# A change to a kernel

A Trainium2 kernel in raw Bass. Each change is traced through the code before it is run; then its result is given, and at the end why.

## The inputs

The reference program's inputs, by name, type and shape:

~~~text
x: float32 [16, 256, 256]
itok_B_0_6: int32 [16]
L0_cond_down_w: float32 [8, 256, 128]
L0_cond_down_b: float32 [8, 128]
L0_cond_up_w: float32 [8, 128, 256]
L0_cond_up_b: float32 [8, 256]
L0_cond_ln_g: float32 [8, 256]
L0_cond_ln_b: float32 [8, 256]
L0_ffn_gate_w: float32 [256, 8]
L0_ffn_gate_b: float32 [8]
L0_ffn_sh_w1: float32 [256, 1024]
L0_ffn_sh_b1: float32 [1024]
L0_ffn_sh_w2: float32 [1024, 256]
L0_ffn_sh_b2: float32 [256]
L0_ffn_ew1: float32 [8, 256, 1024]
L0_ffn_eb1: float32 [8, 1024]
L0_ffn_ew2: float32 [8, 1024, 256]
L0_ffn_eb2: float32 [8, 256]
~~~

## The kernel

This version passes the check below.

~~~python
import concourse.bass as bass
from concourse import mybir
from contextlib import ExitStack
F32 = mybir.dt.float32
F16 = mybir.dt.float16
I32 = mybir.dt.int32
U32 = mybir.dt.uint32
ALU = mybir.AluOpType
ACT = mybir.ActivationFunctionType
AX = mybir.AxisListType
ABSMAX = bass.bass_isa.ReduceOp.absmax
B, S, D = 16, 256, 256
NE, I = 8, 1024
P = 128
NT = B * S // P
TS = 256
NF = 2 * B * S // TS
NX = NF - 1 + NE
FULL = (2 * B * S - NE * (TS - 1)) // TS
SLOTS = NX * TS
EXPMASK = 0x7F800000
TINY = 1e-30
GR = 16
class Lane:
    def __init__(self, sem):
        self.sem, self.done, self.queue, self.passed = sem, 0, [], {}
    def wait(self, *tokens):
        for token in tokens:
            if token is None:
                continue
            sem, value = token
            if self.passed.get(id(sem), 0) < value:
                self.passed[id(sem)] = value
                self.queue.append(lambda eng, s=sem, v=value: eng.wait_ge(s, v))
    def do(self, make):
        self.done += 1
        self.queue.append(lambda eng, s=self.sem: make(eng).then_inc(s, 1))
        return (self.sem, self.done)
    def more(self, make):
        self.queue.append(lambda eng: make(eng))
    def dma(self, slot, make):
        slot[1] += 16
        self.queue.append(lambda eng, s=slot[0]: make(eng).then_inc(s, 16))
        return (slot[0], slot[1])
    def play(self, eng):
        for step in self.queue:
            step(eng)
def adaln_moe(nc, x, ids, wpack, vecs, gnb, gate_w, gate_b, w1, w2, b1, b2, out):
    ctx = ExitStack()
    with ctx:
        def sb(name, shape, dt):
            return ctx.enter_context(nc.sbuf_tensor(name, shape, dt))
        def sem(name):
            return ctx.enter_context(nc.semaphore(name))
        def slot(name):
            return [sem(name), 0]
        xs_d = nc.dram_tensor("xs_sorted", (SLOTS, D), F32, kind="Internal").ap()
        ys_d = nc.dram_tensor("ys_sorted", (SLOTS, D), F32, kind="Internal").ap()
        ws_d = nc.dram_tensor("w_split", (NE, 2, P, 2 * 2048), F16, kind="Internal").ap()
        prm_d = nc.dram_tensor("prm", (NE, P, 16), F32, kind="Internal").ap()
        pe, act, dve, pool, sp = (Lane(sem(n)) for n in ("pe_n", "act_n", "dve_n", "pool_n", "sp_n"))
        acc = sb("acc", [P, NT, D], F32)
        xl = sb("xl", [P, NT, D], F32)
        xTh = sb("xTh", [P, B, 2 * TS], F16)
        xTl = sb("xTl", [P, B, 2 * TS], F16)
        wsh = sb("wsh", [P, 2, 2, 2048], F16)
        wreg = sb("wreg", [P, 8192], F32)
        stage01 = sb("stage01", [P, 2, 2048], F32)
        ereg = sb("ereg", [P, 4096], F32)
        hf = sb("hf", [P, 4, 512], F32)
        hh = sb("hh", [P, 2, 2048], F16)
        hl = sb("hl", [P, 2, 2048], F16)
        b2s = sb("b2s", [P, D], F32)
        prm = sb("prm_t", [P, 3, 16], F32)
        prms = sb("prms", [P, 16], F32)
        prmw = sb("prmw", [P, 2, 16], F32)
        Lt = sb("Lt", [P, NT * NE], F32)
        zT = sb("zT", [P, 2, D], F32)
        ident = sb("ident", [P, P], F32)
        tri = sb("tri", [P, P], F32)
        ones = sb("ones", [P, P], F32)
        gw = sb("gw", [P, 2, NE], F32)
        gb = sb("gb", [P, NE], F32)
        gnb_t = sb("gnb_t", [P, 32], F32)
        b1t = sb("b1t", [P, NE + 1, 8], F32)
        mxs = sb("mxs", [P, NE + 3], F32)
        mxa = sb("mxa", [P, NE + 3], F32)
        sm = sb("sm", [P, 32], F32)
        idt = sb("idt", [1, B], I32)
        etab = sb("etab", [1, NX + 1], I32)
        st = sb("st", [P, 3, 2, 6], F32)
        mv = sb("mv", [P, 3, 2, 2], F32)
        rs = sb("rs", [P, 3, 5, 2], F32)
        wt = sb("wt", [P, 2, NT], F32)
        pos = sb("pos", [P, 2, NT], I32)
        stage = [stage01[:, 0, :], stage01[:, 1, :], ereg[:, 0:2048], ereg[:, 2048:4096]]
        xg = ereg[:, 0:1024].rearrange("p (s j d) -> p s j d", s=2, j=2)
        xgh = ereg[:, 1024:1536].bitcast(F16).rearrange("p (s n) -> p s n", s=2)
        xgl = ereg[:, 1536:2048].bitcast(F16).rearrange("p (s n) -> p s n", s=2)
        yo = ereg[:, 2048:3072].rearrange("p (s j d) -> p s j d", s=2, j=2)
        b2t = ereg[:, 3072:3840].rearrange("p (s d) -> p s d", s=3)
        def views(at, width, n):
            return [wreg[:, a:a + width] for a in range(at, at + n * width, width)]
        wpk = views(0, 513, 3)
        xT = views(1540, 512, 2)
        yb = views(2564, 512, 3)
        xlT = wreg[:, 4100:4612]
        row = views(4612, 3 * D, 2)
        vec = views(6148, 2 * D, 3)
        rt = views(0, 256, 3)
        small = views(768, 1024, 1)[0]
        we = wreg[:, :].bitcast(F16).rearrange("p (s m h n) -> p s m h n", s=2, m=2, h=2)
        hf16 = hf[:, :, :].rearrange("p a b -> p (a b)").bitcast(F16).rearrange("p (h n) -> p h n", h=2)
        yg = xl[:, :, :].rearrange("p (r two) d -> p r two d", two=2)
        H = [ctx.enter_context(nc.psum_tensor(f"H{i}", [P, 512], F32)) for i in range(4)]
        Y = [ctx.enter_context(nc.psum_tensor(f"Y{i}", [P, 512], F32)) for i in range(2)]
        T = [ctx.enter_context(nc.psum_tensor(f"T{i}", [P, 512], F32)) for i in range(2)]
        PG = (H[3], H[2])
        d_small, d_ids, d_zero, d_sc = slot("d_small"), slot("d_ids"), slot("d_zero"), slot("d_sc")
        d_x = [slot(f"d_x{i}") for i in range(B)]
        d_wp = [slot(f"d_wp{i}") for i in range(3)]
        d_row = [slot(f"d_row{i}") for i in range(2)]
        d_st = [slot(f"d_st{i}") for i in range(4)]
        d_ws = [slot(f"d_ws{i}") for i in range(7)]
        d_pw = [slot(f"d_pw{i}") for i in range(2)]
        d_w1 = [slot(f"d_w1{i}") for i in range(2)]
        d_w2 = [slot(f"d_w2{i}") for i in range(2)]
        d_xg = [slot(f"d_xg{i}") for i in range(2)]
        d_pr = [slot(f"d_pr{i}") for i in range(3)]
        d_ys = [slot(f"d_ys{i}") for i in range(2)]
        d_g = [slot(f"d_g{i}") for i in range(GR)]
        d_out = slot("d_out")
        t_zero = dve.do(lambda e: e.memset(xl[:, 24:32, :], 0.0))
        dve.do(lambda e: e.memset(prmw[:, :, :], 0.0))
        zrows = xl[:, 24:32, :].rearrange("p a n -> p (a n)")
        xs_v = xs_d[FULL * TS:SLOTS, :].rearrange("(p a) d -> p (a d)", p=P)
        n0 = (NX - FULL) * TS * D // P
        clears = list(range(0, n0, 2048))
        t_xs0 = [None]
        def clear_rows():
            if clears:
                a = clears.pop(0)
                n = min(2048, n0 - a)
                act.wait(t_zero)
                t_xs0[0] = act.dma(d_zero, lambda e: e.dma_start(xs_v[:, a:a + n], zrows[:, 0:n]))
        t_ids = sp.dma(d_ids, lambda e: e.dma_start(idt[:, :], ids.rearrange("(a b) -> a b", a=1)))
        t_x = [None] * B
        def load_x(b):
            t_x[b] = sp.dma(d_x[b], lambda e: e.dma_start(
                acc[:, 2 * b:2 * b + 2, :], x[b].rearrange("(j p) d -> p j d", p=P)))
        t_wp, t_row = [None] * B, [None] * B
        free_wp, free_row = [None] * 3, [None] * 2
        def load_adapter(b):
            sp.wait(free_wp[b % 3])
            def make(e):
                r = e.value_load(idt[0:1, b:b + 1], min_val=0, max_val=NE - 1)
                return e.dma_start(wpk[b % 3], wpack[bass.ds(r, 1), :, :].rearrange("a p n -> p (a n)"))
            t_wp[b] = sp.dma(d_wp[b % 3], make)
        def load_row(b):
            sp.wait(free_row[b % 2])
            def make(e):
                r = e.value_load(idt[0:1, b:b + 1], min_val=0, max_val=NE - 1)
                return e.dma_start(row[b % 2][0:1, :], vecs[bass.ds(r, 1), :])
            t_row[b] = sp.dma(d_row[b % 2], make)
        t_stage = {}
        free_stage = [(), (), (), ()]
        units = [(NE, 0), (NE, 1)] + [(e, m) for e in range(NE) for m in range(2)]
        def load_stage(u, by=sp):
            ex, m = units[u]
            by.wait(*free_stage[u % 4])
            src = w1[ex].rearrange("(k p) n -> p k n", p=P) if m == 0 else w2[ex].rearrange("(k p) n -> p k n", p=P)
            dst = stage[u % 4].rearrange("p (k n) -> p k n", k=2 if m == 0 else 8)
            t_stage[u] = by.dma(d_st[u % 4], lambda e: e.dma_start(dst, src))
        load_x(0)
        sp.wait(t_ids)
        load_adapter(0)
        load_row(0)
        for dst, src in ((gnb_t[:, :], gnb.rearrange("t e (a c) -> (t e a) c", c=32)),
                         (b1t[:, :, :], b1),
                         (gw[:, :, :], gate_w.rearrange("(k p) e -> p k e", p=P)),
                         (gb[:, :], gate_b.rearrange("(a e) -> a e", a=1).broadcast_to([P, NE])),
                         (b2s[:, :], b2[NE:NE + 1, :].broadcast_to([P, D]))):
            t_small = sp.dma(d_small, lambda e, d=dst, s=src: e.dma_start(d, s, allow_slow_non_contiguous=True))
        load_x(1)
        load_adapter(1)
        load_row(1)
        load_adapter(2)
        load_stage(0, act)
        load_x(2)
        load_stage(1, act)
        for b in range(3, 6):
            load_x(b)
        t_m = pool.do(lambda e: e.memset(ident[:, :], 0.0))
        t_m = pool.do(lambda e: e.memset(ones[:, :], 1.0))
        pool.wait(t_m)
        t_id = pool.do(lambda e: e.affine_select(out=ident[:, :], in_=ident[:, :], compare_op=ALU.not_equal,
                                                 fill=1.0, base=0, pattern=[[-1, P]], channel_multiplier=1))
        t_tri = pool.do(lambda e: e.affine_select(out=tri[:, :], in_=ones[:, :], compare_op=ALU.is_gt,
                                                  fill=0.0, base=0, pattern=[[1, P]], channel_multiplier=-1))
        XS, XI, XM = sm[:, 0:1], sm[:, 1:2], sm[:, 2:3]
        HI_, TMP, WI, HB = sm[:, 3:4], sm[:, 4:5], sm[:, 5:6], sm[:, 6:7]
        def d1(make):
            t = dve.do(make)
            dve.wait(t)
            return t
        def weave(*chains):
            chains = [list(c) for c in chains]
            last = [None] * len(chains)
            while any(chains):
                for i, c in enumerate(chains):
                    if c:
                        dve.wait(last[i])
                        last[i] = c.pop(0)()
            return last
        def v(make):
            return lambda: dve.do(make)
        def pow2_chain(src, inverse, scale):
            return [v(lambda e: e.tensor_scalar(TMP.bitcast(I32), src.bitcast(I32), EXPMASK, None, ALU.bitwise_and)),
                    v(lambda e: e.tensor_scalar(inverse, TMP, TINY, 2.0 ** -14, ALU.max, ALU.mult)),
                    v(lambda e: e.reciprocal(scale, inverse))]
        def pow2(src, inverse, scale):
            t, = weave(pow2_chain(src, inverse, scale))
            dve.wait(t)
            return t
        dve.wait(t_small)
        dve.do(lambda e: e.tensor_reduce(mxs[:, 0:NE + 1], b1t[:, :, :], AX.X, ALU.max, apply_absolute_value=True))
        dve.do(lambda e: e.memset(mxs[:, NE + 1:NE + 3], 0.0))
        dve.wait((dve.sem, dve.done))
        dve.do(lambda e: e.tensor_reduce(mxs[0:64, NE + 1:NE + 2], gnb_t[0:64, :], AX.X, ALU.max,
                                         apply_absolute_value=True))
        t_mxs = dve.do(lambda e: e.tensor_reduce(mxs[64:128, NE + 2:NE + 3], gnb_t[64:128, :], AX.X, ALU.max,
                                                 apply_absolute_value=True))
        pool.wait(t_mxs)
        t_mxa = pool.do(lambda e: e.partition_all_reduce(mxa[:, :], mxs[:, :], P, ABSMAX))
        dve.wait(t_mxa)
        d1(lambda e: e.tensor_scalar(XM, mxa[:, NE + 1:NE + 2], 16.0, mxa[:, NE + 2:NE + 3], ALU.mult, ALU.add))
        XN = sm[:, 7:8]
        bound = sm[:, 24:32].rearrange("p (u q) -> p u q", q=4)
        d1(lambda e: e.tensor_scalar(XN, mxa[:, NE + 1:NE + 2], mxa[:, NE + 2:NE + 3], 256.0, ALU.add, ALU.mult))
        t_xs = pow2(XM, XI, XS)
        dve.do(lambda e: e.tensor_copy(prms[:, 0:8], b1t[:, NE, :]))
        t_lo, t_prmw = {}, {}
        phase1_over = []
        t_junk = [None]
        def unit_max(u):
            part = sm[:, 16 + 4 * (u % 2):20 + 4 * (u % 2)]
            if u >= U1:
                unit_out_free(u)
            act.wait(t_stage[u])
            for q in range(4):
                to = H[1][:, :] if u < U1 else unit_dst(u)[:, 0, q * 512:(q + 1) * 512]
                if u < U1:
                    act.wait(t_junk[0])
                t = t_junk[0] = act.do(lambda e, q=q, to=to: e.activation(to, stage[u % 4][:, q * 512:(q + 1) * 512],
                                                              ACT.Abs, accum_out=part[:, q:q + 1]))
            pool.wait(t)
            t_bound[u] = pool.do(lambda e: e.partition_all_reduce(bound[:, u % 2, :], part, P, ABSMAX))
        UNIT_STEP = [0, 1, 3, 5, 7, 9, 11, 13, 15, 17, 18, 19]
        U1 = len(UNIT_STEP)
        def unit_out_free(u):
            if u >= U1:
                act.wait(*phase1_over)
            if u >= U1 + 4:
                act.wait(t_store[u - 4])
            elif 5 <= u < U1:
                act.wait(t_store[u - 3])
        def unit_dst(u):
            ex, m = units[u]
            if ex == NE:
                return wsh[:, m, :, :]
            if u < U1:
                return (hh[:, :, :], hl[:, :, :], hf16)[u % 3]
            return we[:, u % 4 // 2, u % 2, :, :]
        def unit_prm(u):
            ex, _ = units[u]
            return prms if ex == NE else prmw[:, ex % 2, :]
        def unit_scale(u):
            ex, m = units[u]
            pr = unit_prm(u)
            gm = sm[:, 8:9]
            scale = sm[:, 12 + u % 2:13 + u % 2]
            dve.wait(t_bound[u])
            if ex < NE and ex >= 2 and m == 0:
                dve.wait(t_pwst[ex - 2])
            steps = [v(lambda e: e.tensor_reduce(gm, bound[:, u % 2, :], AX.X, ALU.max))]
            if m == 0:
                if ex < NE:
                    steps.append(v(lambda e: e.tensor_copy(pr[:, 0:8], b1t[:, ex, :])))
                steps += pow2_chain(gm, WI, scale)
                steps += [v(lambda e: e.tensor_scalar(HB, gm, XN, mxa[:, ex:ex + 1], ALU.mult, ALU.add)),
                          v(lambda e: e.tensor_scalar(pr[:, 8:9], WI, XI, None, ALU.mult))]
                steps += pow2_chain(HB, HI_, pr[:, 9:10])
            else:
                steps += pow2_chain(gm, WI, scale)
                steps.append(v(lambda e: e.tensor_scalar(pr[:, 10:11], WI, HI_, None, ALU.mult)))
            done = steps[-1]
            def note():
                t_scale[u] = t_prmw[ex] = done()
                return t_scale[u]
            steps[-1] = note
            return steps
        def unit_high(u):
            hi = unit_dst(u)[:, 0, :]
            unit_out_free(u)
            act.wait(t_scale[u], t_stage[u])
            t_high[u] = act.do(lambda e: e.activation(hi, stage[u % 4], ACT.Copy, scale=sm[:, 12 + u % 2:13 + u % 2]))
        def unit_low(u):
            hi, lo = unit_dst(u)[:, 0, :], unit_dst(u)[:, 1, :]
            dve.wait(t_high[u])
            t_lo[u] = dve.do(lambda e: e.scalar_tensor_tensor(lo, stage[u % 4], sm[:, 12 + u % 2:13 + u % 2], hi,
                                                              ALU.mult, ALU.subtract))
            free_stage[u % 4] = (t_lo[u],)
            if u + 4 < len(units):
                load_stage(u + 4)
            if u >= 2:
                unit_store(u)
        t_store, t_pwst, t_bound, t_scale, t_high = {}, {}, {}, {}, {}
        def unit_store(u):
            ex, m = units[u]
            sp.wait(t_lo[u])
            t_store[u] = sp.dma(d_ws[4 + u % 3 if u < U1 else u % 4], lambda e: e.dma_start(
                ws_d[ex, m, :, :], unit_dst(u).rearrange("p h n -> p (h n)")))
            if m == 1:
                sp.wait(t_prmw[ex])
                t_pwst[ex] = sp.dma(d_pw[ex % 2], lambda e: e.dma_start(prm_d[ex, :, :], prmw[:, ex % 2, :]))
        def v3(a):
            return a.rearrange("p (i e) -> p i e", e=NE)
        L, MX = v3(Lt[:, :]), v3(wreg[:, 7684:7940])
        ixf = wreg[:, 7940:8004].rearrange("p (i q) -> p i q", q=2)
        ix8 = wreg[:, 8004:8036].rearrange("p (r i e) -> p r i e", r=2, e=8)
        MMf = wreg[:, 2048:2304]
        MM, M1, M2, EX, SC = (v3(wreg[:, a:a + 256]) for a in range(2048, 3328, 256))
        r_iota = sb("r_iota", [P, NE], F32)
        i_t = wreg[:, 8036:8036 + NX].bitcast(I32)
        carve = [0]
        def scratch(*shape, parts=P, dt=F32):
            n = 1
            for d_ in shape:
                n *= d_
            a = small[0:parts, carve[0]:carve[0] + n]
            carve[0] += n
            a = a if dt == F32 else a.bitcast(dt)
            return a if len(shape) == 1 else a.rearrange("p (a b) -> p a b", b=shape[1])
        r_iotat = scratch(NX, parts=1)
        rw = scratch(4, NT)
        ce = scratch(8, NE)
        ci = scratch(2, NE, dt=I32)
        posf = scratch(2, NT)
        ge = scratch(NX, NE, parts=1)
        ef = scratch(2, NX, parts=1)
        t = pool.do(lambda e: e.iota(i_t[:, :], pattern=[[1, NX]], base=0, channel_multiplier=0))
        dve.wait(t)
        d1(lambda e: e.tensor_copy(r_iota[:, :], i_t[:, 0:NE]))
        def bc(ap, shape):
            return ap.broadcast_to(shape)
        tk = {}
        def before(name, b):
            return None if b < 0 else tk[name, b]
        def p1_transpose(b):
            pe.wait(t_x[b], t_id)
            pe.wait(before("xT", b - 1))
            for j in range(2):
                for k in range(2):
                    f = pe.do if (j, k) == (1, 1) else pe.more
                    t = f(lambda e, j=j, k=k: e.transpose(T[0][:, k * 256 + j * P:k * 256 + (j + 1) * P],
                                                          acc[:, 2 * b + j, k * P:(k + 1) * P], ident[:, :]))
            tk["tx", b] = t
            act.wait(t, before("z", b - 2))
            tk["xT", b] = act.do(lambda e: e.activation(xT[b % 2], T[0][:, :], ACT.Copy))
        def p1_down(b):
            pe.wait(t_wp[b], tk["xT", b], before("zT", b - 1))
            for k in range(2):
                f = pe.do if k else pe.more
                t = f(lambda e, k=k: e.matmul(H[0][:, 0:256], wpk[b % 3][:, k * P:(k + 1) * P],
                                              xT[b % 2][:, k * 256:(k + 1) * 256], start=k == 0, stop=k == 1))
            tk["z", b] = t
            act.wait(t, before("yp", b - 2))
            tk["zT", b] = act.do(lambda e: e.activation(zT[:, b % 2, :], H[0][:, 0:256], ACT.Relu,
                                                        bias=wpk[b % 3][:, 512:513]))
        def p1_up(b):
            pe.wait(tk["zT", b], before("y", b - 2), t_id)
            for j in range(2):
                o = Y[b % 2][:, j * D:(j + 1) * D]
                f = pe.do if j else pe.more
                t = f(lambda e, j=j, o=o: e.matmul(o, zT[:, b % 2, j * P:(j + 1) * P], wpk[b % 3][:, 256:512],
                                                   start=True, stop=True))
            tk["yp", b] = free_wp[b % 3] = t
            dve.wait(t, tk["xb", b])
            tk["y", b] = d1(lambda e: e.tensor_tensor(yb[b % 3], Y[b % 2][:, :], yb[b % 3], ALU.add))
            for j in range(2):
                t = dve.do(lambda e, j=j: e.bn_stats(st[:, b % 3, j, :], yb[b % 3][:, j * D:(j + 1) * D]))
            dve.wait(t)
            for j in range(2):
                t = dve.do(lambda e, j=j: e.bn_aggr(mv[:, b % 3, j, :], st[:, b % 3, j, :]))
            dve.wait(t)
            r = rs[:, b % 3, :, :]
            tk["var", b] = dve.do(lambda e: e.tensor_scalar(r[:, 0, :], mv[:, b % 3, :, 1], 1e-5, None, ALU.add))
        def p1_tables(b):
            pool.wait(t_row[b], before("xl", b - 3), t_x[b], t_small)
            tk["vec", b] = pool.do(lambda e: e.partition_broadcast(vec[b % 3], row[b % 2][0:1, D:3 * D]))
            t = pool.do(lambda e: e.partition_broadcast(row[b % 2][:, 0:D], row[b % 2][0:1, 0:D]))
            pool.wait(t)
            a = acc[:, 2 * b:2 * b + 2, :]
            tk["xb", b] = free_row[b % 2] = pool.do(lambda e: e.tensor_tensor(
                yb[b % 3].rearrange("p (j d) -> p j d", j=2), a,
                row[b % 2][:, 0:D].unsqueeze(1).broadcast_to([P, 2, D]), ALU.add))
            pool.wait(tk["tx", b])
            tk["b2s", b] = pool.do(lambda e: e.tensor_tensor(
                a, a, b2s[:, :].unsqueeze(1).broadcast_to([P, 2, D]), ALU.add))
        def p1_sqrt(b):
            r = rs[:, b % 3, :, :]
            act.wait(tk["var", b])
            tk["sd", b] = act.do(lambda e: e.activation(r[:, 1, :], r[:, 0, :], ACT.Sqrt))
        def p1_norm(b):
            r = rs[:, b % 3, :, :]
            a = yb[b % 3]
            dve.wait(tk["sd", b])
            def centre():
                dve.wait(tk["vec", b])
                for j in range(2):
                    t = dve.do(lambda e, j=j: e.scalar_tensor_tensor(
                        a[:, j * D:(j + 1) * D], a[:, j * D:(j + 1) * D], mv[:, b % 3, j, 0:1],
                        vec[b % 3][:, 0:D], ALU.subtract, ALU.mult))
                return t
            def scaled():
                dve.wait(t_xs0[0] if b >= 12 else None)
                for j in range(2):
                    t = dve.do(lambda e, j=j: e.scalar_tensor_tensor(
                        xl[:, 2 * b + j, :], a[:, j * D:(j + 1) * D], r[:, 4, j:j + 1],
                        vec[b % 3][:, D:2 * D], ALU.mult, ALU.add))
                tk["xl", b] = t
                return t
            return [v(lambda e: e.reciprocal(r[:, 2, :], r[:, 1, :])),
                    v(lambda e: e.tensor_tensor(r[:, 3, :], r[:, 2, :], r[:, 2, :], ALU.mult)),
                    v(lambda e: e.tensor_tensor(r[:, 3, :], r[:, 3, :], r[:, 0, :], ALU.mult)),
                    v(lambda e: e.tensor_scalar(r[:, 3, :], r[:, 3, :], -0.5, 1.5, ALU.mult, ALU.add)),
                    v(lambda e: e.tensor_tensor(r[:, 4, :], r[:, 2, :], r[:, 3, :], ALU.mult)),
                    centre, scaled]
        def p1_acc(b):
            t = tk["xl", b]
            pool.wait(t, tk["b2s", b])
            tk["acc", b] = pool.do(lambda e: e.tensor_tensor(
                acc[:, 2 * b:2 * b + 2, :], acc[:, 2 * b:2 * b + 2, :], xl[:, 2 * b:2 * b + 2, :], ALU.add))
        def p1_split(b):
            pe.wait(tk["xl", b], before("xlT", b - 1))
            for j in range(2):
                for k in range(2):
                    f = pe.do if (j, k) == (1, 1) else pe.more
                    t = f(lambda e, j=j, k=k: e.transpose(T[1][:, k * 256 + j * P:k * 256 + (j + 1) * P],
                                                          xl[:, 2 * b + j, k * P:(k + 1) * P], ident[:, :]))
            act.wait(t, before("lg", b - 1), before("xlo", b - 1))
            tk["xlT", b] = act.do(lambda e: e.activation(xlT, T[1][:, :], ACT.Copy))
        def p1_high(b):
            act.wait(tk["xlT", b], t_xs)
            tk["xhi", b] = act.do(lambda e: e.activation(xTh[:, b, :], xlT, ACT.Copy, scale=XS))
        def p1_low(b):
            dve.wait(tk["xhi", b])
            tk["xlo", b] = dve.do(lambda e: e.scalar_tensor_tensor(xTl[:, b, :], xlT, XS, xTh[:, b, :],
                                                                   ALU.mult, ALU.subtract))
        def p1_logits(b):
            pe.wait(tk["xlT", b], t_small, before("L", b - 2))
            for j in range(2):
                for k in range(2):
                    f = pe.do if (j, k) == (1, 1) else pe.more
                    i = 2 * b + j
                    t = f(lambda e, i=i, j=j, k=k: e.matmul(
                        PG[b % 2][:, j * NE:(j + 1) * NE], xlT[:, k * 256 + j * P:k * 256 + (j + 1) * P],
                        gw[:, k, :], start=k == 0, stop=k == 1))
            tk["lg", b] = t
        def at(s, lag, *stages):
            if 0 <= s - lag < B:
                for stage_ in stages:
                    stage_(s - lag)
        def p1_top(b):
            dve.wait(tk["lg", b], t_small)
            i = 2 * b
            def logits():
                tk["L", b] = dve.do(lambda e: e.tensor_tensor(
                    L[:, i:i + 2, :], PG[b % 2][:, 0:2 * NE].rearrange("p (i e) -> p i e", e=NE),
                    bc(gb[:, :].unsqueeze(1), [P, 2, NE]), ALU.add))
                return tk["L", b]
            def largest():
                dve.do(lambda e: e.max(MX[:, i, :], L[:, i, :]))
                return dve.do(lambda e: e.max(MX[:, i + 1, :], L[:, i + 1, :]))
            def which():
                for j in range(2):
                    t = dve.do(lambda e, j=j: e.max_index(ix8[:, b % 2, j, :].bitcast(U32), MX[:, i + j, :],
                                                          L[:, i + j, :]))
                return t
            def number():
                tk["top", b] = dve.do(lambda e: e.tensor_copy(ixf[:, i:i + 2, :],
                                                              ix8[:, b % 2, :, 0:2].bitcast(U32)))
                return tk["top", b]
            return [logits, largest, which, number]
        for s in range(max(B + 7, UNIT_STEP[-1] + 3)):
            scaling = [u for u in range(U1) if s == UNIT_STEP[u] + 1]
            weave(*[c(s - lag) for lag, c in ((7, p1_top), (4, p1_norm)) if 0 <= s - lag < B],
                  *[unit_scale(u) for u in scaling])
            at(s, 4, p1_acc)
            at(s, 1, p1_tables)
            at(s, 2, p1_up)
            at(s, 6, p1_logits)
            at(s, 5, p1_split)
            at(s, 1, p1_down)
            at(s, 5, p1_high)
            if s + 6 < B:
                load_x(s + 6)
            at(s, 0, p1_transpose)
            if 3 <= s + 1 < B and s >= 2:
                load_adapter(s + 1)
            if 1 <= s < B - 1:
                load_row(s + 1)
            at(s, 2, p1_sqrt)
            at(s, 5, p1_low)
            if 1 <= s <= 2:
                load_stage(s + 1)
            if s >= 4:
                clear_rows()
            for u in range(U1):
                if s == UNIT_STEP[u] + 2:
                    unit_low(u)
            for u in range(U1):
                if s == UNIT_STEP[u]:
                    unit_max(u)
            for u in scaling:
                unit_high(u)
        phase1_over += [(l.sem, l.done) for l in (pe, act, pool, dve)]
        NS = 8
        tiles = [("s", b) for b in range(NS)] + [("e", t) for t in range(NX)] + [("s", b) for b in range(NS, B)]
        first_e, last_e = NS, NS + NX - 1
        K = {}
        def prior(name, k, *c):
            if k < 0 or (name in ("t", "xs", "ys") and tiles[k][0] == "s"):
                return None
            return K[(name, k) + c]
        hh_free = (t_store[U1 - 3], t_store[U1 - 2], t_store[U1 - 1])
        def operands(k):
            kind, n = tiles[k]
            if kind == "s":
                W = [[wsh[:, m, h, :] for h in range(2)] for m in range(2)]
                return xTh[:, n, :], xTl[:, n, :], W, prms, (tk["xlo", n], t_lo[0], t_lo[1], t_prmw[NE])
            W = [[we[:, k % 2, m, h, :] for h in range(2)] for m in range(2)]
            return xgh[:, k % 2, :], xgl[:, k % 2, :], W, prm[:, k % 3, :], (K["xs", k], K["w1", k])
        def gemm1(k):
            xh, xlo, W, _, ready = operands(k)
            pe.wait(*ready)
            for c in range(4):
                pe.wait(prior("a", k - 1, c), *((t_L,) if k == 0 and c >= 2 else ()),
                        *((t_bound[U1 - 1],) if k == 0 else ()))
                for half in range(2):
                    col = (2 * c + half) * P
                    terms = [(q, h, xo) for q in range(2) for h, xo in ((0, xh), (0, xlo), (1, xh))]
                    for i, (q, h, xo) in enumerate(terms):
                        f = pe.do if half == 1 and i == 5 else pe.more
                        t = f(lambda e, c=c, col=col, half=half, i=i, q=q, h=h, xo=xo: e.matmul(
                            H[c][:, half * 256:(half + 1) * 256], W[0][h][:, q * 1024 + col:q * 1024 + col + P],
                            xo[:, q * 256:(q + 1) * 256], start=i == 0, stop=i == 5))
                K["h", k, c] = t
            K["g1", k] = t
        def activate(k, between):
            kind, n = tiles[k]
            _, _, _, pr, ready = operands(k)
            for c in range(4):
                act.wait(K["h", k, c], prior("lo", k - 1, c), *((K["p", k],) if kind == "e" else ready),
                         *(hh_free if k == 0 else ()))
                for half in range(2):
                    ch = 2 * c + half
                    ta = act.do(lambda e, ch=ch, half=half, c=c: e.activation(
                        hf[:, c, half * 256:(half + 1) * 256], H[c][:, half * 256:(half + 1) * 256],
                        ACT.Gelu_apprx_tanh, bias=pr[:, ch:ch + 1], scale=pr[:, 8:9]))
                K["a", k, c] = ta
                dst = slice(c * 512, (c + 1) * 512)
                free = (prior("g2", k - 2),) + (hh_free if k < 2 else ())
                if kind == "s" and c % 2:
                    act.wait(ta, *free)
                    t = act.do(lambda e, c=c, dst=dst: e.activation(hh[:, k % 2, dst], hf[:, c, :], ACT.Copy,
                                                                    scale=pr[:, 9:10]))
                    dve.wait(*free)
                else:
                    dve.wait(ta, *free)
                    if kind == "e":
                        dve.wait(K["p", k])
                    t = dve.do(lambda e, c=c, dst=dst: e.tensor_scalar(hh[:, k % 2, dst], hf[:, c, :], pr[:, 9:10],
                                                                       None, ALU.mult))
                dve.wait(t)
                K["lo", k, c] = dve.do(lambda e, c=c, dst=dst: e.scalar_tensor_tensor(
                    hl[:, k % 2, dst], hf[:, c, :], pr[:, 9:10], hh[:, k % 2, dst], ALU.mult, ALU.subtract))
                between(4 * k + c)
        shp = [P, NT, NE]
        t_L = tk["L", B - 1]
        d1(lambda e: e.tensor_copy(r_iotat, i_t[0:1, :]))
        dve.wait(tk["top", B - 1])
        for q, M in enumerate((M1, M2)):
            t = dve.do(lambda e, q=q, M=M: e.tensor_tensor(M, bc(ixf[:, :, q:q + 1], shp),
                                                           bc(r_iota[:, :].unsqueeze(1), shp), ALU.is_equal))
        dve.wait(t)
        t_M = d1(lambda e: e.tensor_tensor(MM, M1, M2, ALU.add))
        gemm1(0)
        pe.wait(t_M, t_tri)
        pe.more(lambda e: e.matmul(T[0][:, 0:256], tri[:, :], MMf, start=True, stop=True))
        t_rank = pe.do(lambda e: e.matmul(T[0][:, 256:512], ones[:, :], MMf, start=True, stop=True))
        def softmax_in():
            t = dve.do(lambda e: e.tensor_tensor(rw[:, 0, :].unsqueeze(2), MX[:, :, 1:2], MX[:, :, 0:1], ALU.subtract))
            act.wait(t)
            act.do(lambda e: e.activation(EX, SC, ACT.Exp))
            K["ex"] = act.do(lambda e: e.activation(rw[:, 1, :], rw[:, 0, :], ACT.Exp))
            return t
        def exp_done():
            dve.wait(K["ex"])
            return dve.do(lambda e: e.reduce_sum(rw[:, 2, :], EX, AX.X))
        def noted(name, make):
            def step():
                K[name] = dve.do(make)
                return K[name]
            return step
        weave([v(lambda e: e.tensor_tensor(SC, L, bc(MX[:, :, 0:1], shp), ALU.subtract)), softmax_in])
        weights = [exp_done,
                   v(lambda e: e.reciprocal(rw[:, 2, :], rw[:, 2, :])),
                   v(lambda e: e.tensor_tensor(rw[:, 1, :], rw[:, 1, :], rw[:, 2, :], ALU.mult)),
                   v(lambda e: e.tensor_tensor(rw[:, 3, :], rw[:, 2, :], rw[:, 1, :], ALU.add)),
                   v(lambda e: e.tensor_scalar(rw[:, 3, :], rw[:, 3, :], 1e-9, None, ALU.add)),
                   v(lambda e: e.reciprocal(rw[:, 3, :], rw[:, 3, :])),
                   v(lambda e: e.tensor_tensor(wt[:, 0, :], rw[:, 2, :], rw[:, 3, :], ALU.mult)),
                   noted("wt", lambda e: e.tensor_tensor(wt[:, 1, :], rw[:, 1, :], rw[:, 3, :], ALU.mult))]
        dve.wait(t_rank)
        A, Bq, TOT = v3(rt[0]), v3(rt[1]), v3(rt[2])
        rank = v3(T[0][:, 0:256])
        d1(lambda e: e.tensor_copy(rt[0], T[0][:, 256:512]))
        d1(lambda e: e.tensor_tensor(TOT, rank, v3(rt[0]), ALU.subtract))
        count = []
        for h in (1, 2, 4, 8, 16):
            def doubled(A=A, Bq=Bq, h=h):
                dve.do(lambda e: e.tensor_tensor(Bq[:, h:, :], A[:, h:, :], A[:, :NT - h, :], ALU.add))
                return dve.do(lambda e: e.tensor_copy(Bq[:, :h, :], A[:, :h, :]))
            count.append(doubled)
            A, Bq = Bq, A
        count += [v(lambda e: e.tensor_copy(ci[:, 0, :], A[:, NT - 1, :])),
                  v(lambda e: e.tensor_scalar(ci[:, 1, :], ci[:, 0, :], 8, None, ALU.arith_shift_right)),
                  v(lambda e: e.tensor_copy(ce[:, 0, :], ci[:, 1, :]))]
        a, c = 0, 1
        for h in (1, 2, 4):
            def doubled(a=a, c=c, h=h):
                dve.do(lambda e: e.tensor_tensor(ce[:, c, h:], ce[:, a, h:], ce[:, a, :NE - h], ALU.add))
                return dve.do(lambda e: e.tensor_copy(ce[:, c, :h], ce[:, a, :h]))
            count.append(doubled)
            a, c = c, (c + 1 if a == 0 else (2 if c == 1 else 3))
        cum = ce[:, a, :]
        count += [v(lambda e: e.tensor_tensor(ce[:, 4, :], cum, ce[:, 0, :], ALU.subtract)),
                  v(lambda e: e.tensor_scalar(ce[:, 4, :], ce[:, 4, :], float(TS), None, ALU.mult)),
                  v(lambda e: e.tensor_scalar(ce[:, 5, :], ce[:, 0, :], float(TS), None, ALU.mult)),
                  v(lambda e: e.tensor_tensor(ce[:, 6, :], ce[:, 4, :], ce[:, 5, :], ALU.add)),
                  v(lambda e: e.tensor_scalar(ce[:, 7, :], r_iota[:, :], float(NF - 1), float(TS), ALU.add, ALU.mult)),
                  v(lambda e: e.tensor_tensor(ce[:, 7, :], ce[:, 7, :], ce[:, 6, :], ALU.subtract))]
        t, _ = weave(count, weights)
        dve.wait(t)
        t_route = K["wt"]
        d1(lambda e: e.tensor_tensor(A, A, TOT, ALU.add))
        d1(lambda e: e.tensor_tensor(TOT, A, bc(ce[:, 5, :].unsqueeze(1), shp), ALU.is_ge))
        sh2 = [1, NX, NE]
        where = [v(lambda e: e.tensor_tensor(A, A, bc(ce[:, 4, :].unsqueeze(1), shp), ALU.add)),
                 v(lambda e: e.tensor_tensor(A, A, TOT, ALU.add))]
        far = [v(lambda e: e.tensor_tensor(TOT, TOT, bc(ce[:, 7, :].unsqueeze(1), shp), ALU.mult))]
        weave(far, where)
        dve.wait((dve.sem, dve.done))
        for q, M in enumerate((M1, M2)):
            t = dve.do(lambda e, M=M: e.tensor_tensor(M, M, A, ALU.mult))
        dve.wait(t)
        for q, M in enumerate((M1, M2)):
            t = dve.do(lambda e, q=q, M=M: e.reduce_sum(posf[:, q, :], M, AX.X))
        dve.wait(t)
        t_pos = dve.do(lambda e: e.tensor_copy(pos[:, :, :], posf[:, :, :]))
        d1(lambda e: e.tensor_tensor(ge[:, :, :], bc(r_iotat.unsqueeze(2), sh2),
                                     bc(cum[0:1, :].unsqueeze(1), sh2), ALU.is_ge))
        d1(lambda e: e.reduce_sum(ef[:, 0, :], ge[:, :, :], AX.X))
        d1(lambda e: e.scalar_tensor_tensor(ef[:, 1, :], ef[:, 0, :], float(NE), ef[:, 0, :], ALU.is_lt, ALU.mult))
        d1(lambda e: e.tensor_scalar(ef[:, 1, NF:], r_iotat[:, NF:], 1.0 - NF, None, ALU.add))
        t_etab = d1(lambda e: e.tensor_copy(etab[:, 0:NX], ef[:, 1, :]))
        phase1_over += [t_etab, t_rank]
        assert not clears
        assert not clears
        pool.wait(t_pos, t_xs0[0], *[(l.sem, l.done) for l in (pool,)])
        pool_scatter = []
        for i in range(NT):
            for q in range(2):
                pool_scatter.append((i, q))
        pass
        t_sc = [None]
        def scatter(n):
            for _ in range(n):
                if pool_scatter:
                    i, q = pool_scatter.pop(0)
                    t_sc[0] = pool.dma(d_sc, lambda e, i=i, q=q: e.indirect_dma_start(
                        xs_d, bass.IndirectOffsetOnAxis(pos[:, q, i:i + 1], 0), xl[:, i, :], None))
        def load_expert(k, what):
            kind, n = tiles[k]
            if kind != "e":
                return
            def weights(m, dst, slot_):
                def make(e):
                    r = e.value_load(etab[0:1, n:n + 1], min_val=0, max_val=NE - 1)
                    return e.dma_start(dst, ws_d[bass.ds(r, 1), m, :, :].rearrange("a p n -> p (a n)"))
                return sp.dma(slot_, make)
            sp.wait(t_etab, *t_store.values(), *t_pwst.values())
            if what == "w1":
                sp.wait(prior("g1", k - 2))
                K["w1", k] = weights(0, we[:, k % 2, 0, :, :].rearrange("p h n -> p (h n)"), d_w1[k % 2])
            elif what == "w2":
                sp.wait(prior("g2", k - 2))
                K["w2", k] = weights(1, we[:, k % 2, 1, :, :].rearrange("p h n -> p (h n)"), d_w2[k % 2])
            elif what == "x":
                sp.wait(prior("t", k - 2), t_sc[0])
                K["x", k] = sp.dma(d_xg[k % 2], lambda e: e.dma_start(
                    xg[:, k % 2, :, :], xs_d[n * TS:(n + 1) * TS, :].rearrange("(j p) d -> p j d", p=P)))
            else:
                sp.wait(prior("ev", k - 3))
                d_pr[k % 3][1] += 16
                def make(e):
                    r = e.value_load(etab[0:1, n:n + 1], min_val=0, max_val=NE - 1)
                    e.dma_start(prm[:, k % 3, :], prm_d[bass.ds(r, 1), :, :].rearrange("a p n -> p (a n)"))\
                     .then_inc(d_pr[k % 3][0], 16)
                    return e.dma_start(b2t[:, k % 3, :], b2[bass.ds(r, 1), :].broadcast_to([P, D]))
                K["p", k] = sp.dma(d_pr[k % 3], make)
        def turn(k):
            if tiles[k][0] != "e":
                return
            pe.wait(K["x", k], prior("xs", k - 2), *(T_free if k < first_e + 2 else ()))
            for j in range(2):
                for q in range(2):
                    f = pe.do if (j, q) == (1, 1) else pe.more
                    t = f(lambda e, j=j, q=q: e.transpose(T[k % 2][:, q * 256 + j * P:q * 256 + (j + 1) * P],
                                                          xg[:, k % 2, j, q * P:(q + 1) * P], ident[:, :]))
            K["t", k] = t
            act.wait(t, prior("g1", k - 2))
            t = act.do(lambda e: e.activation(xgh[:, k % 2, :], T[k % 2][:, :], ACT.Copy, scale=XS))
            dve.wait(t)
            K["xs", k] = dve.do(lambda e: e.scalar_tensor_tensor(xgl[:, k % 2, :], T[k % 2][:, :], XS,
                                                                 xgh[:, k % 2, :], ALU.mult, ALU.subtract))
        T_free = (tk["xlo", B - 1], t_etab)
        def gemm2(k):
            kind, n = tiles[k]
            _, _, W, pr, _ = operands(k)
            pe.wait(K["lo", k, 3], prior("ev", k - 2))
            if kind == "e":
                pe.wait(K["w2", k])
            for j in range(2):
                for ch in range(8):
                    for n_, (hx, h) in enumerate(((hh, 0), (hh, 1), (hl, 0))):
                        last = j == 1 and ch == 7 and n_ == 2
                        f = pe.do if last else pe.more
                        t = f(lambda e, j=j, ch=ch, hx=hx, h=h, n_=n_: e.matmul(
                            Y[k % 2][:, j * D:(j + 1) * D],
                            hx[:, k % 2, ch * 256 + j * P:ch * 256 + (j + 1) * P],
                            W[1][h][:, ch * D:(ch + 1) * D],
                            start=ch == 0 and n_ == 0, stop=ch == 7 and n_ == 2))
            K["g2", k] = t
            dve.wait(t)
            if kind == "s":
                dve.wait(tk["acc", n])
                a = acc[:, 2 * n:2 * n + 2, :].rearrange("p j d -> p (j d)")
                K["ev", k] = dve.do(lambda e: e.scalar_tensor_tensor(a, Y[k % 2][:, :], pr[:, 10:11], a,
                                                                     ALU.mult, ALU.add))
            else:
                dve.wait(K["p", k], prior("ys", k - 2))
                K["ev", k] = dve.do(lambda e: e.scalar_tensor_tensor(
                    yo[:, k % 2, :, :], Y[k % 2][:, :].rearrange("p (j d) -> p j d", j=2), pr[:, 10:11],
                    bc(b2t[:, k % 3, :].unsqueeze(1), [P, 2, D]), ALU.mult, ALU.add))
        def store_rows(k):
            n = tiles[k][1]
            sp.wait(K["ev", k])
            K["ys", k] = sp.dma(d_ys[k % 2], lambda e: e.dma_start(
                ys_d[n * TS:(n + 1) * TS, :].rearrange("(j p) d -> p j d", p=P), yo[:, k % 2, :, :]))
        PACE, LOW = 4, 4
        def prepass(step):
            for u in range(U1, len(units)):
                at_ = step - PACE * (u - U1)
                if at_ == LOW:
                    unit_low(u)
            for u in range(U1, len(units)):
                at_ = step - PACE * (u - U1)
                if at_ == 3:
                    unit_high(u)
                if at_ == 2:
                    weave(unit_scale(u))
                if at_ == 0:
                    unit_max(u)
            scatter(3)
        G = {}
        def gather(i):
            r = i % GR
            pool.wait(K["ys", last_e], K["ys", last_e - 1], G.get(("o", i - GR)), t_sc[0])
            for q in range(2):
                G["g", i] = pool.dma(d_g[r], lambda e, q=q: e.indirect_dma_start(
                    yg[:, r, q, :], None, ys_d, bass.IndirectOffsetOnAxis(pos[:, q, i:i + 1], 0)))
        def finish(i):
            r = i % GR
            dve.wait(G["g", i], K["ev", sh_of[i // 2]], t_route)
            d1(lambda e: e.scalar_tensor_tensor(acc[:, i, :], yg[:, r, 0, :], wt[:, 0, i:i + 1], acc[:, i, :],
                                                ALU.mult, ALU.add))
            t = d1(lambda e: e.scalar_tensor_tensor(acc[:, i, :], yg[:, r, 1, :], wt[:, 1, i:i + 1], acc[:, i, :],
                                                    ALU.mult, ALU.add))
            G["o", i] = t
            sp.wait(t)
            G["out"] = sp.dma(d_out, lambda e: e.dma_start(
                out[i // 2, (i % 2) * P:(i % 2 + 1) * P, :], acc[:, i, :]))
        sh_of = {n: k for k, (kind, n) in enumerate(tiles) if kind == "s"}
        last = len(tiles) - 1
        for k in range(len(tiles) + 1):
            if k <= last:
                if k > 0:
                    gemm1(k)
                activate(k, prepass if k < first_e else (lambda step: None))
            if k == first_e - 1:
                assert len(t_lo) == len(units) and not pool_scatter
                for kk in (first_e, first_e + 1):
                    load_expert(kk, "x")
                    load_expert(kk, "w1")
            elif first_e <= k <= last - 2:
                load_expert(k + 2, "w1")
                load_expert(k + 2, "x")
            if k + 1 <= last and k != first_e - 1:
                turn(k + 1)
            if k >= 1:
                gemm2(k - 1)
            if k == first_e - 1:
                turn(k + 1)
                load_expert(k + 1, "p")
            if first_e - 1 <= k <= last - 2:
                load_expert(k + 1, "w2")
                load_expert(k + 2, "p")
            if k >= 1 and tiles[k - 1][0] == "e":
                store_rows(k - 1)
            if k > last_e:
                n = k - last_e - 1
                for i in range(5 * n, min(NT, 5 * n + 5)):
                    gather(i)
                for i in range(5 * n - 5, min(NT, 5 * n)):
                    if i >= 0 and sh_of[i // 2] < k:
                        finish(i)
        for i in range(NT):
            if ("g", i) not in G:
                gather(i)
            if ("o", i) not in G:
                finish(i)
        sp.wait(G["out"])
        block = ctx.enter_context(nc.Block())
        block.sync(sp.play)
        block.gpsimd(pool.play)
        block.scalar(act.play)
        block.vector(dve.play)
        block.tensor(pe.play)
def kernel(**inputs):
    import numpy as np
    import concourse.bacc as bacc
    from concourse.bass_utils import run_bass_kernel_spmd
    g = {k: np.ascontiguousarray(v) for k, v in inputs.items()}
    wd, wu = g["L0_cond_down_w"], g["L0_cond_up_w"]
    lay = {
        "x": g["x"],
        "ids": g["itok_B_0_6"],
        "wpack": np.concatenate([wd[:, 0:P, :], wd[:, P:2 * P, :], wu, g["L0_cond_down_b"][:, :, None]], axis=2),
        "vecs": np.concatenate([g["L0_cond_up_b"], g["L0_cond_ln_g"], g["L0_cond_ln_b"]], axis=1),
        "gnb": np.stack([g["L0_cond_ln_g"], g["L0_cond_ln_b"]]),
        "gate_w": g["L0_ffn_gate_w"],
        "gate_b": g["L0_ffn_gate_b"],
        "w1": np.concatenate([g["L0_ffn_ew1"], g["L0_ffn_sh_w1"][None]]),
        "w2": np.concatenate([g["L0_ffn_ew2"], g["L0_ffn_sh_w2"][None]]),
        "b1": np.concatenate([g["L0_ffn_eb1"], g["L0_ffn_sh_b1"][None]]).reshape(NE + 1, I // P, P).transpose(2, 0, 1),
        "b2": np.concatenate([g["L0_ffn_eb2"], g["L0_ffn_sh_b2"][None]]),
    }
    nc = bacc.Bacc("TRN2", target_bir_lowering=False, num_devices=1)
    arrays, args = {}, []
    for name, a in lay.items():
        arrays[f"in_{name}"] = np.ascontiguousarray(a)
        args.append(nc.dram_tensor(f"in_{name}", a.shape, mybir.dt.from_np(a.dtype), kind="ExternalInput").ap())
    args.append(nc.dram_tensor("out_y", (B, S, D), F32, kind="ExternalOutput").ap())
    adaln_moe(nc, *args)
    r = run_bass_kernel_spmd(nc, [arrays], core_ids=[0])
    return r.results[0]["out_y"]
~~~

## The check

Each version is built for the chip and then run in the instruction-level simulator with its race detector on. The run must end, and the outputs must be finite and agree with the reference within bounds. A version can fail by a data race, a semaphore race, a deadlock, NaN or inf, wrong values, a read of memory that it has not written, or a refusal by the build. The simulator fills memory that was never written with NaN and refuses most reads of bytes that still belong to an earlier tile.

## Change 1, to the kernel above

~~~diff
--- before.py
+++ after.py
@@ -242,6 +242,7 @@
         t_lo, t_prmw = {}, {}
         phase1_over = []
         t_junk = [None]
+        ON_POOL = (9, 10, 11)
         def unit_max(u):
             part = sm[:, 16 + 4 * (u % 2):20 + 4 * (u % 2)]
             if u >= U1:
@@ -306,8 +307,9 @@
             t_high[u] = act.do(lambda e: e.activation(hi, stage[u % 4], ACT.Copy, scale=sm[:, 12 + u % 2:13 + u % 2]))
         def unit_low(u):
             hi, lo = unit_dst(u)[:, 0, :], unit_dst(u)[:, 1, :]
-            dve.wait(t_high[u])
-            t_lo[u] = dve.do(lambda e: e.scalar_tensor_tensor(lo, stage[u % 4], sm[:, 12 + u % 2:13 + u % 2], hi,
+            by = pool if u in ON_POOL else dve
+            by.wait(t_high[u])
+            t_lo[u] = by.do(lambda e: e.scalar_tensor_tensor(lo, stage[u % 4], sm[:, 12 + u % 2:13 + u % 2], hi,
                                                               ALU.mult, ALU.subtract))
             free_stage[u % 4] = (t_lo[u],)
             if u + 4 < len(units):
~~~

### Trace

1. Hunk 1 adds the tuple `ON_POOL = (9, 10, 11)`.
Hunk 2 makes `unit_low` pick `by`: the wait on `t_high[u]`, the `scalar_tensor_tensor` and its increment move from `dve_n` to `pool_n` for units 9, 10 and 11. Buffers: `stage[1..3]`, scale columns 13, 12, 13 of `sm`, and `hh`, `hl`, `hf16` as destinations.

2. Trips. `UNIT_STEP[9..11]` is 17, 18, 19. `unit_max` runs at s=17, 18, 19, scale and high at 18, 19, 20, low at 19, 20, 21. The loop runs to max(23, 22), so s=22 is last and all three lows are issued. Units 0 and 8 still take `dve`, as do units 12 to 17 in `prepass`.

3. Operand legality: `stage` is fp32, `hi` and `lo` are fp16, and the pointer scalar is `[P,1]` fp32. All are SBUF, so the ban on GpSimd touching PSUM is not met. Two tensor inputs and one output, all from partition 0. Whether this instruction has a GpSimd form, the Trainium skill does not say. The same engine already takes `tensor_tensor`, which proves less. Some build risk stays.

4. Are the inputs ready for Pool? `unit_high(9)` has `act.wait(t_scale[u], t_stage[u])` and then writes `hi`. Pool waits on `t_high[9]`, so the DMA into `stage[1]`, the DVE write of `sm[:,13]` and the ACT write of `hh[:,0]` all precede. The same chain serves 10 and 11.

5. Is the destination free? Unit 9 writes `hh[:,1]`, last read by the store of unit 6. `unit_out_free(9)` makes ACT wait on `t_store[6]` before the high half, and Pool comes after that. Unit 10 follows `t_store[7]` and unit 11 follows `t_store[8]`.

6. Could DVE overwrite a scale that Pool still reads? Formerly low(9) and scale(11) shared DVE. Now scale(11) at s=20 writes `sm[:,13]`. Its first wait is `dve.wait(t_bound[u])`. At s=19 the low loop comes before the `unit_max` loop, so Pool's queue holds low(9) and then the all-reduce of unit 11. The count in `t_bound[11]` includes low(9)'s increment, and reaching that count needs both. That count also covers ACT's read in high(9), since low(9) waited on it.

7. Unit 12 reuses column 12. Low(10) is at s=20 and `t_bound[12]` comes only in `prepass`, so it covers lows 10 and 11. Column 13 for unit 13 is covered likewise. Scale(10) at s=19 overwrites column 12 used by unit 8, whose low stays on DVE at s=17.

8. Consumers of `t_lo`: `free_stage[u % 4] = (t_lo[u],)` hands the Pool token to `load_stage(13..15)`. `unit_store` has `sp.wait(t_lo[u])`. `wait` is keyed by semaphore, so a Pool token is handled. For units 9 and 11 the parameter store has its own `sp.wait(t_prmw[ex])` on DVE, so it did not lean on the low's engine. Store slot 4 is reused at unit 9 only after `t_store[6]` is met through ACT and Pool.

9. What did DVE lose by dropping the waits on `t_high[9..11]`? Routing reuses `wreg` bytes of `wpk`, `xT` and `yb`. `p1_top(15)` waits on `tk["lg", 15]`; PE had waited on `xlT` of 15 from ACT, which follows every adapter bias read and `xT` write. In `activate(0)`, writes to `hf`, `hh` and `hl` follow `hh_free`, the stores of 9, 10 and 11, each behind its low. `unit_max(12)` waits on `phase1_over`, which includes Pool's count.

10. Pool neighbours: at s=19 `p1_acc(15)` precedes low(9), and the all-reduce of unit 11 follows. They touch `acc`, `bound` and `part`, never bytes of the low. The Trainium skill warns that consecutive Pool instructions do not synchronise the Q7 cores. Low is lane by lane, and its inputs come from ACT, DVE and DMA through semaphores, so no cross-core read arises.

11. Deadlock? Pool low(9) needs high(9), which needs scale(9) and bound(9) from s=17, earlier in Pool's queue. High(11) needs bound(11), behind low(9), which needs only high(9) at s=18. Low(11) needs high(11), which also needs `t_store[8]`, dependent on a DVE low. Every edge points backward in generation order, so there is no cycle.

12. Closures: the lambda does not capture `by`, and `by.do` runs at once. The arithmetic is unchanged, `stage*scale - hi` rounded to fp16.

13. Weighing: the riskiest access is Pool's read of `sm[:,13]` against DVE's scale(11), closed by `dve.wait(t_bound[u])` together with the Pool order at s=19. No ordering fault was found. What remains is whether the build accepts the instruction on GpSimd. The forecast is a pass.

Verdict before the run: it passes the check (chance of passing: 80 in 100).

### Result

The version was refused by the build.

~~~text
ValueError: I-3006: Engine Pool is invalid for TensorScalarPtr instruction. Must be DVE. A scalar_tensor_tensor runs only on the Vector engine (DVE), and the compiler refuses the program. Use nc.vector.scalar_tensor_tensor
  line 849, in adaln_moe: block.gpsimd(pool.play)
  line 47, in play: step(eng)
  line 37, in <lambda>: self.queue.append(lambda eng, s=self.sem: make(eng).then_inc(s, 1))
  line 312, in <lambda>: t_lo[u] = by.do(lambda e: e.scalar_tensor_tensor(lo, stage[u % 4], sm[:, 12 + u % 2:13 + u % 2], hi,
~~~

## Trying a fix

The message refuses the instruction itself: line 312, reached through `pool.play`, puts a `scalar_tensor_tensor` on Pool, lowered as TensorScalarPtr, which "Must be DVE". The line of change 1 that sets it off is `by = pool if u in ON_POOL else dve`, since `by.do` queues the same lambda for units 9, 10 and 11. Step 3 left this form as an open doubt. A repair that keeps units 9, 10 and 11 on Pool has to compute `stage * scale - hi` there from instructions that Pool has. The kernel already runs `tensor_tensor` there, with broadcast operands, in `p1_tables`. A `tensor_scalar` with the pointer scalar could meet the same TensorScalarPtr refusal, so a broadcast scale column is the safer operand. `stage[u % 4]` can hold the product, because its reload waits on `t_lo[u]`. No other printed Pool call uses `scalar_tensor_tensor`.

~~~diff
--- before.py
+++ after.py
@@ -309,7 +309,14 @@
             hi, lo = unit_dst(u)[:, 0, :], unit_dst(u)[:, 1, :]
             by = pool if u in ON_POOL else dve
+            scale = sm[:, 12 + u % 2:13 + u % 2]
             by.wait(t_high[u])
-            t_lo[u] = by.do(lambda e: e.scalar_tensor_tensor(lo, stage[u % 4], sm[:, 12 + u % 2:13 + u % 2], hi,
-                                                              ALU.mult, ALU.subtract))
+            if u in ON_POOL:
+                t = by.do(lambda e: e.tensor_tensor(stage[u % 4], stage[u % 4], scale.broadcast_to([P, 2048]),
+                                                    ALU.mult))
+                by.wait(t)
+                t_lo[u] = by.do(lambda e: e.tensor_tensor(lo, stage[u % 4], hi, ALU.subtract))
+            else:
+                t_lo[u] = by.do(lambda e: e.scalar_tensor_tensor(lo, stage[u % 4], scale, hi,
+                                                                 ALU.mult, ALU.subtract))
             free_stage[u % 4] = (t_lo[u],)
             if u + 4 < len(units):
~~~

Pool now receives only `tensor_tensor`. `t_high[u]` follows ACT's last read of the stage, so the product may overwrite it, and the wait on `t` separates the two Pool instructions. The scale is a power of two, so the fp32 product is exact barring overflow or underflow. `t_lo[u]` names the second increment, and later tokens count both. The remaining risk is a refusal of fp32 and fp16 inputs together on Pool. It is small beside the closed fault. Chance of passing: 86 in 100.

The patched version passed the check.

The pass confirms that Pool takes both `tensor_tensor` instructions, the broadcast scale and the fp32 and fp16 inputs included; the patched version was not run on a chip. The patch cures the fault and keeps units 9, 10 and 11 on Pool. It gives up the fused instruction and overwrites `stage[u % 4]` with the product. Whether `by.wait(t)` is needed was not tested alone. The scale is a power of two only where the clamp at `TINY` in `pow2_chain` does not act, since `1e-30` is not a power of two.

## Why change 1 failed

The rule that decides the case comes from the message: the fused `scalar_tensor_tensor` belongs to the Vector engine, whatever its operands and waits. In the passing kernel this expression stood behind `dve.do`, which kept it legal. Queueing it emits nothing, so the refusal appears only when `block.gpsimd(pool.play)` replays the lane. Ordering, buffers and values play no part.

On a chip. The build refuses this version, so no program exists and nothing reaches a chip.

The trace in hindsight. Step 3 reached the right place and left it open: it checked memory, dtypes and partitions, and noted that `tensor_tensor` on that engine "proves less". Step 13 repeated the doubt and still forecast a pass, so it assumed without support that the builder would accept the move. The printed code gave a warning sign: every `scalar_tensor_tensor` in the passing kernel is queued on `dve`, while Pool's compute calls are `memset`, `affine_select`, `iota`, the partition operations and `tensor_tensor`. That pattern is not proof; the rule itself is in the message.

Step 10 leaves `xl` out of its list, which `p1_acc` reads; the low touches none of its bytes. The unit steps, `sm` columns and store slots of steps 2 to 8 recount correctly. The argument of step 6 holds on the printed lines, and the patched version passed with no further wait on `dve` for that reuse of column 13.

To carry over. When a change moves an instruction to another engine, settle first whether that engine accepts that exact instruction: here the fused `scalar_tensor_tensor` was refused on Pool, while two separate `tensor_tensor` instructions, one with a broadcast scale, were accepted.
